# A change to a kernel

A Trainium2 kernel in Tile. Each change is traced through the code before it is run; then its result is given, and at the end why.

## The inputs

From the reference program:

~~~python
kernel_name = 'mk_gnn_ffn_d4_gnn_r8_32a928'
~~~

The reference program's inputs, by name, type and shape:

~~~text
x: float32 [256, 768]
src: int32 [4096]
dst: int32 [4096]
edge_type_3: int32 [4096]
L0_gnn_query_embs: float32 [8, 64, 768]
L0_gnn_W_rel1: float32 [3, 768, 768]
L0_gnn_W_root1: float32 [768, 768]
L0_gnn_b1: float32 [768]
L0_gnn_W_rel2: float32 [3, 768, 768]
L0_gnn_W_root2: float32 [768, 768]
L0_gnn_b2: float32 [768]
L0_gnn_Wg: float32 [768, 1536]
L0_gnn_bg: float32 [768]
L0_gnn_Wq: float32 [768, 1536]
L0_gnn_bq: float32 [768]
L0_ffn_g1: float32 [768]
L0_ffn_b1: float32 [768]
L0_ffn_g2: float32 [768]
L0_ffn_b2: float32 [768]
L0_ffn_Wr: float32 [768]
L0_ffn_br: float32 []
L0_ffn_Wq: float32 [768, 768]
L0_ffn_bq: float32 [768]
L0_ffn_Wk: float32 [768, 768]
L0_ffn_bk: float32 [768]
L0_ffn_Wv: float32 [768, 768]
L0_ffn_bv: float32 [768]
L0_ffn_Wo: float32 [768, 768]
L0_ffn_bo: float32 [768]
L0_ffn_Wm: float32 [768, 768]
L0_ffn_bm: float32 [768]
L0_ffn_W1: float32 [768, 384]
L0_ffn_bf1: float32 [384]
L0_ffn_W2: float32 [384, 768]
L0_ffn_bf2: float32 [768]
L1_gnn_W1: float32 [768, 1024]
L1_gnn_a_src1: float32 [4, 256]
L1_gnn_a_dst1: float32 [4, 256]
L1_gnn_b1: float32 [1024]
L1_gnn_g1: float32 [1024]
L1_gnn_be1: float32 [1024]
L1_gnn_Wr1: float32 [768, 1024]
L1_gnn_br1: float32 [1024]
L1_gnn_W2: float32 [1024, 768]
L1_gnn_a_src2: float32 [1, 768]
L1_gnn_a_dst2: float32 [1, 768]
L1_gnn_b2: float32 [768]
L1_gnn_g2: float32 [768]
L1_gnn_be2: float32 [768]
L1_gnn_Wr2: float32 [1024, 768]
L1_gnn_br2: float32 [768]
L1_ffn_Wr: float32 [8, 768]
L1_ffn_Wi: float32 [8, 384, 768]
L1_ffn_bi: float32 [8, 384]
L1_ffn_Wo: float32 [8, 768, 384]
L1_ffn_bo: float32 [8, 768]
L2_gnn_W1: float32 [1024, 768]
L2_gnn_att_src1: float32 [8, 128]
L2_gnn_att_dst1: float32 [8, 128]
L2_gnn_b1: float32 [1024]
L2_gnn_W2: float32 [768, 1024]
L2_gnn_att_src2: float32 [1, 768]
L2_gnn_att_dst2: float32 [1, 768]
L2_gnn_b2: float32 [768]
L2_ffn_gate_w: float32 [8, 768]
L2_ffn_gate_b: float32 [8]
L2_ffn_W1: float32 [8, 768, 768]
L2_ffn_B1: float32 [8, 768]
L2_ffn_W3: float32 [8, 768, 768]
L2_ffn_B3: float32 [8, 768]
L2_ffn_W2: float32 [8, 384, 768]
L2_ffn_B2: float32 [8, 768]
L2_ffn_Ws1: float32 [768, 768]
L2_ffn_Bs1: float32 [768]
L2_ffn_Ws3: float32 [768, 768]
L2_ffn_Bs3: float32 [768]
L2_ffn_Ws2: float32 [384, 768]
L2_ffn_Bs2: float32 [768]
L3_gnn_W: float32 [64, 64]
L3_gnn_attn_l: float32 [1, 12, 64]
L3_gnn_attn_r: float32 [1, 12, 64]
L3_gnn_W_res: float32 [64, 64]
L3_ffn_W_qkv: float32 [2304, 768]
L3_ffn_b_qkv: float32 [2304]
L3_ffn_W_gate: float32 [8, 768]
L3_ffn_b_gate: float32 [8]
L3_ffn_A: float32 [8, 16, 768]
L3_ffn_B_lora: float32 [8, 2304, 16]
L3_ffn_W_proj: float32 [768, 768]
L3_ffn_b_proj: float32 [768]
~~~

## The kernel

This version passes the check below. Parts that the changes do not touch are left out, as marked.

~~~python
from contextlib import ExitStack
import concourse.bass as bass
import concourse.tile as tile
from concourse import mybir
from concourse._compat import with_exitstack
from concourse.masks import make_identity
F32 = mybir.dt.float32
BF16 = mybir.dt.bfloat16
F16 = mybir.dt.float16
I32 = mybir.dt.int32
AF = mybir.ActivationFunctionType
OP = mybir.AluOpType
# ... lines 13 to 15 left out
P = 128
N = 256
# ... lines 18 to 22 left out
NB, LQ = 8, 64
RING, PIECE = 8, 3 * D
NPB = N // NB
EPS = 1e-5
BIG = 1e30
# ... lines 28 to 35 left out
COL_AT = {}
# ... lines 37 to 41 left out
SMALL_AT = {}
# ... lines 43 to 47 left out
def graph_ffn_stack_kernel(ctx: ExitStack, tc: tile.TileContext, a: dict, out: bass.AP):
    nc = tc.nc
    const = ctx.enter_context(tc.tile_pool(name="const", bufs=1))
    small = ctx.enter_context(tc.tile_pool(name="small", bufs=2))
    wpool = ctx.enter_context(tc.tile_pool(name="weights", bufs=RING))
    psum = ctx.enter_context(tc.tile_pool(name="psum", bufs=1, space=bass.MemoryType.PSUM))
    psacc = ctx.enter_context(tc.tile_pool(name="psacc", bufs=2, space=bass.MemoryType.PSUM))
    turn, side = [0], [0]
    def one_bank(tag, name):
        return psum.tile([P, 512], F32, tag=tag, name=name, bufs=2 if tag == "al" else 1)
    def bank(name="ps"):
        turn[0] += 1
        return one_bank(("al", "sd", "al", "qy")[turn[0] % 4], name)
    def side_bank(name):
        side[0] += 1
        return one_bank("sd" if side[0] % 3 == 1 else "al", name)
    def acc2(name="acc"):
        return psacc.tile([P, 2, 512], F32, tag="acc", name=name)
    def st(shape, name, dtype=F32, bufs=2):
        return small.tile(shape, dtype, tag=name, name=name, bufs=bufs)
# ... lines 68 to 77 left out
    def mm_t(ps, w, lo, xT, kcs, start=True, stop=True, fixed=False):
# ... lines 79 to 93 left out
    for i, n in enumerate(("src", "dst", "edge_type_3")):
# ... lines 95 to 99 left out
    def col(name, i):
        at = COL_AT[name] + i
        return cols[:, at:at + 1]
    qcols = const.tile([P, 2, KD], F32, name="qcols")
    for i, n in enumerate(("L0_ffn_bq", "L3_ffn_b_qkv")):
        nc.vector.tensor_scalar(qcols[:, i, :], cols[:, COL_AT[n]:COL_AT[n] + KD], QSCALE, None, op0=OP.mult)
    ident = const.tile([P, P], F32, name="ident")
    make_identity(nc, ident)
# ... lines 108 to 110 left out
    pin = tc.keep_in_program_order
    def moments(src, d, c, fixed=False, begin=None):
# ... lines 113 to 116 left out
        for j in range(2):
            if begin is not None:
# ... lines 119 to 130 left out
    def norm_fixed(src, dst, d, c, spread, g=None, b=None, then=None):
# ... lines 132 to 134 left out
        for j in range(2):
            hs = slice(j * w, (j + 1) * w)
            if g is None:
# ... lines 138 to 142 left out
            if then is not None:
                then(j)
    def norm(src, dst, d, c, g=None, b=None, spread=None):
        mv, rs = spread or spread_of(src, d, c)
        nc.vector.reciprocal(rs, rs)
        if g is None:
# ... lines 149 to 155 left out
    def turn_blocks(src, dst, c, ks, step=3, func=AF.Copy):
        for k in ks:
            ps = bank("ps_tr")[:, :step * P].rearrange("p (k n) -> p k n", k=step)
            for j in range(step):
                nc.tensor.transpose(ps[:, j, :], src[:, c, (k + j) * P:(k + j + 1) * P], ident)
            nc.scalar.activation(dst[:, k:k + step, c * P:(c + 1) * P], ps, func)
    def rank_mask(v, n, k, name):
        gt = st([P, NC, n, n], f"gt{n}")
        eq = st([P, NC, n, n], f"eq{n}")
        other = v[:, :, None, :].to_broadcast([P, NC, n, n])
        own = v[:, :, :, None].to_broadcast([P, NC, n, n])
        nc.vector.tensor_tensor(gt, other, own, OP.is_gt)
        nc.vector.tensor_tensor(eq, other, own, OP.is_equal)
        nc.vector.tensor_tensor(eq, eq, tri[:, None, :n, :n].to_broadcast([P, NC, n, n]), OP.mult)
# ... lines 170 to 175 left out
    def softmax8(v):
        m = st([P, NC], "sm_m")
        nc.vector.tensor_reduce(m, v, AX.X, OP.max)
        nc.vector.tensor_tensor(v, v, m[:, :, None].to_broadcast([P, NC, 8]), OP.subtract)
        nc.scalar.activation(v, v, AF.Exp)
    def normalize8(v):
# ... lines 182 to 184 left out
        nc.vector.tensor_tensor(v, v, s[:, :, None].to_broadcast([P, NC, 8]), OP.mult)
# ... lines 186 to 188 left out
        ps = bank("ps_router")
# ... lines 190 to 196 left out
    def attention(pool, qT, kT, v, ctxT):
        def weigh(hp):
            acc = acc2("lg_acc")
            lg = acc.rearrange("p j (c n) -> p j c n", c=NC)
            for c in range(NC):
                for j in range(2):
                    r = slice(j * 64, (j + 1) * 64)
                    nc.tensor.matmul(lg[:, j, c, :], qT[r, hp, c * P:(c + 1) * P], kT[r, hp, :], start=True, stop=True)
# ... lines 205 to 217 left out
        def mix(hp, pr):
            pt = pool.tile([P, 2, NC, N], F32, tag="at_pt", name="at_pt", bufs=2)
            for j in range(2):
                ps = bank("ps_pt").rearrange("p (k n) -> p k n", k=NC)
                for k in range(NC):
                    for c in range(NC):
                        nc.tensor.transpose(ps[:, k, c * P:(c + 1) * P], pr[:, j, c, k * P:(k + 1) * P], ident)
                (nc.vector.tensor_copy if j == 0 else nc.scalar.copy)(pt[:, j, :, :], ps)
# ... lines 226 to 231 left out
            nc.scalar.copy(ctxT[:, hp, :], ps)
        ahead = [weigh(0), weigh(1)]
        for hp in range(KD):
            mix(hp, ahead.pop(0))
            if hp + 2 < KD:
                ahead.append(weigh(hp + 2))
    def dots(pool, a2, xl, c, H, C, ws, heads):
        for h in heads:
            for w, r in enumerate(ws):
# ... lines 241 to 243 left out
    def gat(pool, xl, H, C, a2, cnt, neg, clamp, post, by_pair, ready=None, spread=None, fill=None, depth=6):
        heads = range(0, H, 2)
        units = [(h, d) for h in heads for d in range(NC)] if by_pair else [(h, d) for d in range(NC) for h in heads]
# ... lines 247 to 249 left out
        def source(h, d):
            if h in spreads:
                return
            if ready is not None:
                ready(h)
            spreads[h] = ps = one_bank("al", "ps_row").rearrange("p (k n) -> p k n", k=2)
            if spread is not None:
                spread(h, w, ps)
                return
            for j in range(w):
                for c in range(NC):
                    pin(nc.tensor.matmul(ps[:, j, c * P:(c + 1) * P], a2[:, 0, c, h + j:h + j + 1].to_broadcast([P, P]), ident,
# ... lines 262 to 269 left out
        def least(h, d):
            z = zs[h, d]
            m = st([P, 2], "gat_m", bufs=5)
            for j in range(w):
                pin(nc.vector.tensor_tensor_reduce(z[:, j, :], z[:, j, :], neg[:, d, :], -1.0, 3e38, OP.add, OP.min,
# ... lines 275 to 279 left out
        def counted(h, d):
# ... lines 281 to 283 left out
            for j in range(w):
                pin(nc.vector.tensor_tensor_reduce(z[:, j, :], z[:, j, :], cnt[:, d, :], 1.0, 0.0, OP.mult, OP.add,
                                                   accum_out=rs[d][:, h + j:h + j + 1]))
        def turn(h, d):
            tps[h, d] = ps = one_bank("sd" if units.index((h, d)) % 2 else "qy", "ps_pt").rearrange(
                "p (h s n) -> p h s n", h=2, s=NC)
            for j in range(w):
                for s in range(NC):
                    pin(nc.tensor.transpose(ps[:, j, s, :], zs[h, d][:, j, s * P:(s + 1) * P], ident))
        def keep(h, d):
            pts[h, d] = pt = pool.tile([P, 2, NC, P], F32, tag="gat_pt", name="gat_pt", bufs=3)
            pin(nc.scalar.copy(pt[:, :w], tps[h, d][:, :w]))
        def mix(h, d):
            if d not in accs:
                accs[d] = acc2("gat_acc")
            for lo in range(h * C, (h + w) * C, wide):
                i, at, j = lo // half, lo % half, lo // C - h
                for s in range(NC):
                    pin(nc.tensor.matmul(accs[d][:, i, at:at + wide], pts[h, d][:, j, s, :], xl[:, s, lo:lo + wide],
                                         start=s == 0, stop=s == NC - 1))
            if by_pair and (h + w) % (H // 2) == 0:
                due.append((d, range(h + w - H // 2, h + w)))
            elif not by_pair and h + w == H:
                due.append((d, range(H)))
# ... lines 308 to 312 left out
        ms, n = {}, len(units)
        for t in range(-3, n + 3):
            now, due = due, []
            if t + 3 < n:
                source(*units[t + 3])
            if 0 <= t + 2 < n:
                summed(*units[t + 2])
            if 0 <= t < n:
                ms[t] = least(*units[t])
                exps(*units[t], ms[t])
            if 0 <= t + 1 < n:
                leaky(*units[t + 1])
            if 0 <= t - 2 < n:
                keep(*units[t - 2])
            if 0 <= t - 1 < n:
                counted(*units[t - 1])
                turn(*units[t - 1])
            for args in now:
                settle(*args)
            if fill is not None:
                fill()
            if 0 <= t - 2 < n:
                mix(*units[t - 2])
        for args in due:
            settle(*args)
    def scaled(dst, acc, r, C, H, hs, d, plus):
# ... lines 339 to 342 left out
        for h in hs:
            i, at, s = h * C // half, h * C % half, slice(h * C, (h + 1) * C)
            pin(nc.vector.scalar_tensor_tensor(dst[:, d, s], acc[:, i, at:at + C], r[:, h:h + 1], plus[:, s],
                                               op0=OP.mult, op1=OP.add))
    def products(w, xT, kcs, m, put):
        h = m // 2
        for c in range(NC):
            acc = acc2("side_acc")
# ... lines 351 to 356 left out
    held = ctx.enter_context(tc.tile_pool(name="keep", bufs=1, space=bass.MemoryType.DRAM))
    def bias_store(pool, name, n, w):
        at, m = COL_AT[name], w * 8 * n
        ps = bank("ps_b")
        nc.tensor.transpose(ps[:m, :P], cols[:, at:at + m], ident)
# ... lines 362 to 386 left out
    with tc.tile_pool(name="g0", bufs=1) as g0, tc.tile_pool(name="g0t", bufs=2) as g0t, \
            tc.tile_pool(name="g0s", bufs=3) as g0s, tc.tile_pool(name="g0w", bufs=5) as g0w:
# ... lines 389 to 399 left out
        def z_of(w, hT, z, c, i, fixed=False):
            ps = acc2("ps_z")[:, 0, :384] if fixed else bank("ps_z")[:, :384]
# ... lines 402 to 406 left out
            nc.scalar.copy(z[:, c, i * 384:(i + 1) * 384], ps)
        ws = [load_w(a["L0_gnn_W_rel1"][r], "w_rel") for r in range(NREL)]
        w_root = load_w(a["L0_gnn_W_root1"], "w_root")
        qT = g0.tile([P, KD, NB * LQ], F32, name="qT")
        nc.sync.dma_start(qT, a["L0_gnn_qT"].rearrange("(c p) n -> p c n", p=P))
# ... lines 412 to 417 left out
        with tc.tile_pool(name="graph", bufs=1) as gp, tc.tile_pool(name="onehot", bufs=5) as oh:
# ... lines 419 to 430 left out
            accs = [acc2(f"cnt_acc{s}") for s in range(NC)]
            last = NE // P - 1
            for e in range(NE // P):
                src1 = oh.tile([P, N], BF16, name="src1")
                nc.vector.tensor_scalar(src1, iota_h[:, :N], idf[:, 0, e:e + 1], None, op0=OP.is_equal)
                key1 = oh.tile([P, NREL * N], BF16, name="key1")
                nc.vector.tensor_scalar(key1, iota_h, key[:, e:e + 1], None, op0=OP.is_equal)
# ... lines 438 to 448 left out
            deg = acc2("deg")
# ... lines 450 to 465 left out
            for d in range(NC):
                for s in range(NC):
                    nc.tensor.transpose(ps[:, d, s * P:(s + 1) * P], allT[:, s, d * P:(d + 1) * P], ident)
# ... lines 469 to 475 left out
        sela = gt.tile([P, 8, LQ], BF16, name="sela")
        selb = gt.tile([P, 2, 8, LQ], BF16, name="selb")
        nc.vector.tensor_copy(sela[0:64], ident[0:64, None, 0:64].to_broadcast([64, 8, LQ]))
        nc.vector.tensor_copy(sela[64:P], ident[64:P, None, 64:P].to_broadcast([64, 8, LQ]))
        id16 = ident[64:P, 64:P].rearrange("p (t n) -> p t n", t=4)
# ... lines 481 to 483 left out
        for i in range(2):
            nc.vector.tensor_copy(selb[0:64, i], ident[0:64, None, 0:64].to_broadcast([64, 8, LQ]))
            nc.vector.tensor_copy(selb[64:P, i], nodes[64:P, i * 8:(i + 1) * 8, None].to_broadcast([64, 8, LQ]))
        steps, pending = [0], []
        def later(n, *fns):
            pending.append((steps[0] + n, fns))
# ... lines 490 to 495 left out
        def split3(ps, name, then):
            t = g0s.tile([P, 576], F32, tag="stg", name=name)
            parts = t.bitcast(BF16).rearrange("p (s d) -> p s d", s=3)
            later(0, lambda: pin(nc.scalar.copy(parts[:, 0, :], ps)))
            later(1, lambda: pin(nc.vector.tensor_tensor(ps, ps, parts[:, 0, :], OP.subtract)))
            later(6, lambda: pin(nc.scalar.copy(parts[:, 1, :], ps)))
            later(7, lambda: pin(nc.vector.tensor_tensor(parts[:, 2, :], ps, parts[:, 1, :], OP.subtract)))
            later(7, lambda: then(parts))
        def q_terms(w, c, i):
            fs = slice(i * 384, (i + 1) * 384)
            ps = side_bank("ps_qg")[:, :384]
            for k in range(KD):
                pin(nc.tensor.matmul(ps, qT[:, k, c * P:(c + 1) * P], w(k, i * 384, (i + 1) * 384),
# ... lines 509 to 544 left out
        def alpha_nodes(w, hT, c):
            al_ps[c] = [one_bank("al", "ps_alpha")[:, :384] for _ in range(2)]
            for i in range(2):
                for k in range(KD):
                    pin(nc.tensor.matmul(al_ps[c][i], hT[:, k, c * P:(c + 1) * P], w(k, i * 384, (i + 1) * 384),
                                         start=k == 0, stop=False))
                    yield
        blended = set()
        def z_beside(w, hT, c, i, put):
            ps = one_bank("sd", "ps_z")[:, :384]
            for k in range(KD):
                while (c, k // 2) not in blended:
                    yield
                pin(nc.tensor.matmul(ps, hT[:, k, c * P:(c + 1) * P], w(k, i * 384, (i + 1) * 384),
                                     start=k == 0, stop=k == KD - 1))
                if k == KD - 1:
                    later(1, lambda: put(i, ps))
                yield
        def put_here(z):
            return lambda i, ps: pin(nc.scalar.copy(z[:, i * 3:(i + 1) * 3, :], ps.rearrange("p (o n) -> p o n", o=3)))
        def put_away(stored):
            def put(i, ps):
                t = g0s.tile([P, 576], F32, tag="stg", name="z_half")[:, :384]
                pin(nc.scalar.copy(t, ps))
                nc.sync.dma_start(stored[i], t)
            return put
        summed = {}
        def pause(n):
            for _ in range(n):
                yield
        def alpha_gates(w, qiT, c, first=0, last=KD):
            for f in range(first, last):
                while not all((b, f) in summed and steps[0] >= summed[b, f] + 5 for b in range(c * 4, c * 4 + 4)):
                    yield
                for i in range(2):
                    pin(nc.tensor.matmul(al_ps[c][i], qiT[:, f, c * P:(c + 1) * P], w(f, i * 384, (i + 1) * 384),
                                         start=False, stop=f == KD - 1))
                    yield
        def blend(hT, qiT, nT, qy, c):
            cs = slice(c * P, (c + 1) * P)
            als = []
            def take():
                for i in range(2):
                    als.append(g0s.tile([P, 576], F32, tag="stg", name="al")[:, :384])
# ... lines 589 to 598 stand in the diff
                    tag = "sd" if c == 0 or t == 0 else "al"
                    sg.append(one_bank(tag, "ps_blend")[:, :256].rearrange("p (k n) -> p k n", k=2))
                    for k in range(2):
                        o = t * 2 + k
                        pin(nc.tensor.transpose(sg[0][:, k, :], als[o // 3][:, (o % 3) * P:(o % 3 + 1) * P], ident))
                    pin(nc.scalar.activation(th, qiT[:, ks, cs], AF.Tanh))
                def weigh(t=t, th=th, old=old, new=new, sg=sg):
                    pin(nc.vector.tensor_tensor(new, th, old, OP.subtract))
                    for k in range(2):
                        pin(nc.scalar.activation(sg[0][:, k, :], sg[0][:, k, :], AF.Sigmoid,
                                                 bias=col("L0_gnn_bq", t * 2 + k)))
                def mix(th=th, old=old, new=new, sg=sg, t=t):
                    pin(nc.vector.tensor_tensor(th, sg[0], new, OP.mult))
                    pin(nc.vector.tensor_tensor(new, th, old, OP.add))
                    blended.add((c, t))
                later(first + gap * t, turn_up)
                later(first + gap * t + (c == 0), weigh)
                later(first + gap * t + 2 * (c == 0), mix)
            return iter(())
        def residual(hT, c):
            acc = acc2("ps_h")
            for o in range(KD):
                pin(nc.tensor.transpose(acc[:, o // 3, o % 3 * P:(o % 3 + 1) * P], hT[:, o, c * P:(c + 1) * P], ident))
            def take(j):
                xs = x[:, c, j * 384:(j + 1) * 384]
                pin(nc.vector.tensor_tensor(xs, acc[:, j, :384], xs, OP.add))
            return take
        def run(*gens):
            for g in gens:
                for _ in g:
                    steps[0] += 100
                    flush()
                steps[0] += 100
                flush()
        def chained(*makers):
            for make in makers:
                yield from make()
        z0 = None
        for layer in range(2):
            summed.clear()
            blended.clear()
            bias = ("L0_gnn_b1", "L0_gnn_b2")[layer]
            if layer == 0:
                run(q_terms(w_gb, 0, 0), q_terms(w_gb, 0, 1))
            gT = feature_tile("gT")
            for o in range(KD):
                ps = bank("ps_rgcn")[:, :N]
                mm_t(ps, w_root, o * P, hT, KD, stop=False)
                for r in range(NREL):
                    for s in range(NC):
                        z = zs[r][:, s, o * P:(o + 1) * P] if z0 is None or r or s else z0[:, o, :]
# ... lines 650 to 652 left out
            wa = load_w(a["L0_gnn_WqAT"], "w_qa")
            wb = load_w(a["L0_gnn_WqBT"], "w_qb")
            qiT = g0.tile([P, KD, N], F32, tag="qiT", name="qiT")
            nT = feature_tile("nT")
            qy = one_bank("qy", "ps_qy")
            if layer == 0:
                ws = [load_w(a["L0_gnn_W_rel2"][r], "w_rel") for r in range(NREL)]
                z0, z1 = qiT[:, :, :P], dram.tile([2, P, 384], F32, tag="z1", name="z1", bufs=1)
                run(q_terms(w_gb, 1, 0))
                side[0] = 0
                beside = chained(lambda: q_terms(w_gb, 1, 1), lambda: node_terms(w_ga, gT, 1, 0),
                                 lambda: q_terms(w_gb, 2, 0), lambda: q_terms(w_gb, 3, 0),
                                 lambda: node_terms(w_ga, gT, 1, 1), lambda: q_terms(w_gb, 2, 1),
                                 lambda: q_terms(w_gb, 3, 1), lambda: pause(2), lambda: alpha_nodes(wa, gT, 0),
                                 lambda: alpha_gates(wb, qiT, 0), lambda: blend(gT, qiT, nT, qy, 0),
                                 lambda: pause(2), lambda: alpha_nodes(wa, gT, 1),
                                 lambda: z_beside(ws[0], nT, 0, 0, put_here(z0)), lambda: alpha_gates(wb, qiT, 1, 0, 1),
                                 lambda: z_beside(ws[0], nT, 0, 1, put_here(z0)), lambda: alpha_gates(wb, qiT, 1, 1, 2),
                                 lambda: z_beside(ws[1], nT, 0, 0, put_away(z1)), lambda: alpha_gates(wb, qiT, 1, 2, 3),
                                 lambda: z_beside(ws[1], nT, 0, 1, put_away(z1)), lambda: alpha_gates(wb, qiT, 1, 3))
            else:
                run(node_terms(w_ga, gT, 1, 0))
                side[0] = 0
                beside = chained(lambda: node_terms(w_ga, gT, 1, 1), lambda: pause(10), lambda: alpha_nodes(wa, gT, 0),
                                 lambda: alpha_gates(wb, qiT, 0), lambda: blend(gT, qiT, nT, qy, 0),
                                 lambda: pause(3), lambda: alpha_nodes(wa, gT, 1), lambda: alpha_gates(wb, qiT, 1))
            def form(b, f):
                fs = slice(f * P, (f + 1) * P)
                g = wtile("gate", (NPB, LQ))
                for u in range(2):
                    acc = acc2("gate_acc")
                    for i in range(2):
                        pin(nc.tensor.matmul(acc[:, i, :], ga[:, b, fs], sela, start=True, stop=False))
                        pin(nc.tensor.matmul(acc[:, i, :], gb[0:112, u, b, fs], selb[0:112, i], start=False, stop=True))
                    steps[0] += 1
                    next(beside, None)
                    if layer == 0 and u and n >= half * KD - 2:
                        next(beside, None)
                    flush()
                    pin(nc.scalar.activation(g[:, u * 16:(u + 1) * 16, :].rearrange("p n l -> p (n l)"),
                                             acc.rearrange("p a n -> p (a n)"), AF.Sigmoid, bias=bg[:, f:f + 1]))
                return g
# ... lines 695 to 723 stand in the diff
            if layer == 0:
                zs = [wtile("z", (NC, D)) for _ in range(NREL)]
                more = [(2, 0, 1)] + [(r, 1, i) for r in range(NREL) for i in range(2)]
                z_of(ws[2], hT, zs[2], 0, 0, True)
            for _ in beside:
                steps[0] += 1
                flush()
            if layer == 0:
                for i in range(2):
                    nc.sync.dma_start(zs[1][:, 0, i * 384:(i + 1) * 384], z1[i])
                w_root = load_w(a["L0_gnn_W_root2"], "w_root")
                w_ga = load_w(a["L0_gnn_WgAT"], "w_ga")
            while pending:
                steps[0] += 1
                flush()
            blend(gT, qiT, nT, qy, 1)
            while pending or more:
                steps[0] += 1
                flush()
                if more and not pending:
                    r, c, i = more.pop(0)
                    z_of(ws[r], hT, zs[r], c, i, True)
        ends = residual(hT, 1)
        gate_ctx.close()
    rel_ctx.close()
    rows = ctx.enter_context(tc.tile_pool(name="rows", bufs=5))
    masks = ctx.enter_context(tc.tile_pool(name="masks", bufs=1))
    cnt = masks.tile([P, NC, N], F32, name="cnt")
    nc.sync.dma_start(cnt, kept)
    neg = masks.tile([P, NC, N], F32, name="neg")
    cnt1 = masks.tile([P, NC, N], F32, name="cnt1")
    neg1 = masks.tile([P, NC, N], F32, name="neg1")
    def wide(name):
        return masks.tile([P, 2048], F32, tag="wide", name=name)
    def normed():
        return wide("xn")[:, :NC * D].rearrange("p (c d) -> p c d", c=NC)
    def row(name):
        src = a[name]
        t = rows.tile([P, 1024], F32, tag="row", name="row")[:, :src.shape[0]]
        nc.gpsimd.dma_start(t, src.partition_broadcast(P))
        return t
    with tc.tile_pool(name="f0", bufs=4) as f0, tc.tile_pool(name="f0t", bufs=5) as f0t, \
            tc.tile_pool(name="f0a", bufs=3) as f0a:
# ... lines 767 to 782 left out
        before = f0a.tile([P, NC, N], F32, name="before", bufs=1)
        for c in range(NC):
            bi = f0a.tile([P, N], I32, name="before_i", bufs=1)
            nc.gpsimd.iota(bi, pattern=[[1, N]], base=-c * P, channel_multiplier=-1)
            nc.vector.tensor_scalar(before[:, c, :], bi, 0.0, None, op0=OP.is_lt)
        ps = bank("ps_score")[:, :N]
        for k in range(KD):
            nc.tensor.matmul(ps, col("L0_ffn_Wr", k).to_broadcast([P, P]), nT[:, k, :], start=k == 0, stop=k == KD - 1)
        sc = f0a.tile([P, N], F32, name="sc", bufs=1)
        at = SMALL_AT["L0_ffn_br"]
        nc.scalar.activation(sc, ps, AF.Sigmoid, bias=smalls[:, at:at + 1])
# ... lines 794 to 796 left out
        wcol = f0a.tile([P, NC], F32, name="wcol", bufs=1)
        for c in range(NC):
            t1 = f0a.tile([P, N], F32, name="t1", bufs=2)
            t2 = f0a.tile([P, N], F32, name="t2", bufs=2)
            nc.vector.tensor_tensor(t1[:, :P], sc[:, c * P:(c + 1) * P], ident, OP.mult)
            nc.vector.tensor_reduce(own[:, c:c + 1], t1[:, :P], AX.X, OP.add)
            nc.vector.tensor_scalar(t1, sc, own[:, c:c + 1], None, op0=OP.is_lt)
            nc.vector.scalar_tensor_tensor(t2, sc, own[:, c:c + 1], before[:, c, :], op0=OP.is_equal, op1=OP.mult)
            nc.vector.tensor_tensor(t1, t1, t2, OP.add)
            nc.vector.tensor_reduce(mask[:, c:c + 1], t1, AX.X, OP.add)
        top = float(max(1, int(round(0.15 * N))))
        nc.vector.tensor_scalar(keep, mask, top, None, op0=OP.is_ge)
        nc.vector.tensor_scalar(mask, mask, top, None, op0=OP.is_lt)
        tot = st([P, 1], "sc_tot")
        nc.vector.tensor_reduce(tot, sc, AX.X, OP.add)
        nc.vector.tensor_scalar(tot, tot, 1e-6, None, op0=OP.add)
        nc.vector.reciprocal(tot, tot)
        nc.vector.tensor_scalar(wcol, own, tot, None, op0=OP.mult)
        ps = bank("ps_pool")
        for f in range(KD):
            for c in range(NC):
                nc.tensor.matmul(ps[:, f:f + 1], nrm[:, c, f * P:(f + 1) * P], wcol[:, c:c + 1],
                                 start=c == 0, stop=c == NC - 1)
        pooled = f0a.tile([P, KD], F32, name="pooled", bufs=1)
        nc.vector.tensor_copy(pooled, ps[:, :KD])
        aT, kT = tr("aT"), tr("kT")
        for dst, wn in ((aT, "L0_ffn_Wq"), (kT, "L0_ffn_Wk")):
            w = load_w(a[wn], "w_qk")
            for o in range(KD):
                ps = bank("ps_qk")[:, :N]
                mm_t(ps, w, o * P, nT, KD)
                if dst is aT:
                    nc.scalar.activation(dst[:, o, :], ps, AF.Identity, bias=qcols[:, 0, o:o + 1], scale=QSCALE)
                else:
                    nc.scalar.activation(dst[:, o, :], ps, AF.Identity, bias=col("L0_ffn_bk", o))
        v = nat("v")
        w = load_w(a["L0_ffn_Wv"], "w_v")
        bv = row("L0_ffn_bv")
        for c in range(NC):
            acc = acc2("v_acc")
            mm_n(acc, w, nT, KD, c, D)
            nc.vector.tensor_tensor(halves(v[:, c, :]), acc[:, :, :384], halves(bv), OP.add)
        cT = tr("cT")
        attention(f0a, aT, kT, v, cT)
        nc.vector.tensor_scalar(neg, cnt, 0.0, -BIG, op0=OP.is_equal, op1=OP.mult)
        nc.vector.tensor_copy(cnt1, cnt)
        for d in range(NC):
            nc.vector.tensor_tensor(cnt1[:, d, d * P:(d + 1) * P], cnt[:, d, d * P:(d + 1) * P], ident, OP.add)
        nc.vector.tensor_scalar(neg1, cnt1, 0.0, -BIG, op0=OP.is_equal, op1=OP.mult)
        mT = tr("mT")
        for f in range(KD):
            nc.vector.scalar_tensor_tensor(mT[:, f, :], sc, pooled[:, f:f + 1], nT[:, f, :], op0=OP.mult, op1=OP.add)
        hh, ao = nat("hh"), nat("ao")
        w = load_w(a["L0_ffn_Wo"], "w_o")
        bo, bm = row("L0_ffn_bo"), row("L0_ffn_bm")
        for c in range(NC):
            acc = acc2("o_acc")
            mm_n(acc, w, cT, KD, c, D)
            nc.vector.tensor_tensor(halves(ao[:, c, :]), acc[:, :, :384], halves(bo), OP.add)
            nc.vector.tensor_scalar(ao[:, c, :], ao[:, c, :], mask[:, c:c + 1], None, op0=OP.mult)
            nc.vector.tensor_tensor(ao[:, c, :], ao[:, c, :], hs[:, c, :], OP.add)
            nc.vector.scalar_tensor_tensor(ao[:, c, :], bm, keep[:, c:c + 1], ao[:, c, :], op0=OP.mult, op1=OP.add)
        w = load_w(a["L0_ffn_Wm"], "w_m")
        n2, n2T = nat("n2"), tr("n2T")
        g_row, b_row = row("L0_ffn_g2"), row("L0_ffn_b2")
        accs = []
        for c in range(NC):
            accs.append(acc2("m_acc"))
            mm_n(accs[c], w, mT, KD, c, D)
        for c in range(NC):
            def add(j):
                js = slice(j * 384, (j + 1) * 384)
                pin(nc.vector.scalar_tensor_tensor(hh[:, c, js], accs[c][:, j, :384], keep[:, c:c + 1], ao[:, c, js],
                                                   op0=OP.mult, op1=OP.add))
            norm_fixed(hh, n2, D, c, root(moments(hh, D, c, True, add), True), g_row, b_row,
                       lambda j: turn_blocks(n2, n2T, c, [j * 3]))
        w = load_w(a["L0_ffn_W1"], "w_f1")
        fT = tr("fT")
        for o in range(3):
            ps = bank("ps_f1")[:, :N]
            mm_t(ps, w, o * P, n2T, KD)
            nc.scalar.activation(fT[:, o, :], ps, AF.Gelu, bias=col("L0_ffn_bf1", o))
        w = load_w(a["L0_ffn_W2"], "w_f2")
        bf2 = row("L0_ffn_bf2")
        for c in range(NC):
            nc.vector.tensor_tensor(hh[:, c, :], hh[:, c, :], bf2, OP.add)
            nc.vector.tensor_tensor(x[:, c, :], x[:, c, :], hh[:, c, :], OP.add)
        xn = normed()
        for c in range(NC):
            acc = acc2("f2_acc")
            mm_n(acc, w, fT, 3, c, D)
            nc.vector.tensor_tensor(halves(x[:, c, :]), acc[:, :, :384], halves(x[:, c, :]), OP.add)
            norm(x, xn, D, c)
    def plan(tiles):
        base, room, jump, more = [0] * 8, [0] * 8, [0] * 8, []
        for u, parts in enumerate(tiles):
            at = u * P
            for r, first, n in parts:
                if first == 0:
                    base[r] = at
                assert base[r] + first == at
                room[r] += n
                at += n
        for r in range(8):
            if room[r] < min(N, 2 * N // (r + 1)):
                jump[r] = (len(tiles) + len(more)) * P - room[r] - base[r]
                more.append(r)
        return base, room, jump, more
    def ranked(pool, mask):
        def tmp(shape, name, dtype=F32):
            return pool.tile(shape, dtype, name=name)
        ps = bank("ps_pos")
# ... lines 909 to 916 left out
        total = known[:, 16:24]
        gt, eq = tmp([P, 8, 8], "rank_gt"), tmp([P, 8, 8], "rank_eq")
        other = total[:, None, :].to_broadcast([P, 8, 8])
        own = total[:, :, None].to_broadcast([P, 8, 8])
        nc.vector.tensor_tensor(gt, other, own, OP.is_gt)
        nc.vector.tensor_tensor(eq, other, own, OP.is_equal)
# ... lines 923 to 927 left out
        nc.vector.scalar_tensor_tensor(is_r, rank[:, None, :].to_broadcast([P, 8, 8]), float(P),
                                       by_128[:, :, None].to_broadcast([P, 8, 8]), op0=OP.mult, op1=OP.is_equal)
        nc.vector.tensor_tensor(gt, is_r, by_128[:, None, :].to_broadcast([P, 8, 8]), OP.mult)
# ... lines 931 to 933 left out
        return known[:, :16].rearrange("p (c e) -> p c e", c=NC), total, is_r, who
    def dispatch(pool, plan_t, mask, before, total, is_r):
# ... lines 936 to 938 left out
        for i in range(3):
            nc.vector.tensor_tensor(q[:, i], is_r.rearrange("p r e -> p e r"),
                                    plan_t[:, i, None, :].to_broadcast([P, 8, 8]), OP.mult)
        of = tmp([P, 3, 8], "of_expert")
        nc.vector.tensor_reduce(of, q, AX.X, OP.add)
        full = tmp([P, 8], "over_e")
        nc.vector.tensor_tensor(full, total, of[:, 1], OP.is_gt)
# ... lines 946 to 949 left out
        base, room, jump = (of[:, i, None, :].to_broadcast([P, NC, 8]) for i in range(3))
        v = tmp([P, NC, 8], "row_v")
        nc.vector.tensor_tensor(v, before, room, OP.is_ge)
        nc.vector.tensor_tensor(v, v, jump, OP.mult)
        nc.vector.tensor_tensor(v, v, base, OP.add)
        nc.vector.tensor_tensor(v, v, before, OP.add)
# ... lines 956 to 964 left out
        def rest(cw, first, n):
            weights = tmp([P, NC, 2], "row_w")
            for i, t in enumerate((lo, hi)):
                nc.vector.tensor_tensor(t, t, ends[:, :, i, None].to_broadcast([P, NC, 8]), OP.is_equal)
# ... lines 969 to 972 left out
            mix = neg1.rearrange("p c (j n) -> p c j n", j=2)
            mixT = [cnt1[:, u, :] for u in range(n)]
            for u in range(n):
                for c in range(NC):
                    for j in range(2):
                        nc.vector.tensor_scalar(mix[:, c, j, :], count_up[:, u * P:(u + 1) * P], rel[:, c, j:j + 1],
                                                weights[:, c, j:j + 1], op0=OP.is_equal, op1=OP.mult)
                nc.vector.tensor_tensor(mix[:, :, 0, :], mix[:, :, 0, :], mix[:, :, 1, :], OP.add)
                ps = bank("ps_mix")[:, :N]
                for c in range(NC):
                    nc.tensor.transpose(ps[:, c * P:(c + 1) * P], mix[:, c, 0, :], ident)
                nc.scalar.copy(mixT[u], ps)
# ... lines 985 to 993 left out
        nc.vector.tensor_tensor(t, is_r[:72], sel[:, None, :].to_broadcast([72, 8, 8]), OP.mult)
# ... lines 995 to 997 left out
    def find(pool, places, first, n, name):
        hot = wide("hot").bitcast(BF16).rearrange("p (q m) -> p q m", q=4)[:, :, :n * P]
        for c in range(NC):
            for j in range(2):
                nc.vector.tensor_scalar(hot[:, c * 2 + j, :], count_up[:, :n * P], float(first), places[:, c, j:j + 1],
                                        op0=OP.add, op1=OP.is_equal)
        ps = bank("ps_slot")
# ... lines 1005 to 1008 left out
        slots = pool.tile([P, n], I32, name=name)
# ... lines 1010 to 1020 left out
    def tile_t(pool, xg, name):
        t = pool.tile([P, KD, P], F32, name=name)
        for k in range(0, KD, 3):
            ps = bank("ps_xg")[:, :384].rearrange("p (k n) -> p k n", k=3)
            for j in range(3):
                pin(nc.tensor.transpose(ps[:, j, :], xg[:, (k + j) * P:(k + j + 1) * P], ident))
            nc.scalar.copy(t[:, k:k + 3, :], ps)
        return t
    def first_rows(pool, places, name):
        at = pool.tile([P, NC, P], F32, name="first_at")
        for c in range(NC):
            nc.vector.tensor_scalar(at[:, c, :], count_up[:, :P], places[:, c, 0:1], None, op0=OP.is_equal)
            nc.vector.scalar_tensor_tensor(at[:, c, :], count_up[:, :P], places[:, c, 1:2], at[:, c, :],
                                           op0=OP.is_equal, op1=OP.add)
        t = pool.tile([P, KD, P], F32, name=name)
        for k in range(0, KD, 3):
            ps = bank("ps_xg")[:, :384].rearrange("p (k n) -> p k n", k=3)
            for j in range(3):
                for c in range(NC):
                    pin(nc.tensor.matmul(ps[:, j, :], xn[:, c, (k + j) * P:(k + j + 1) * P], at[:, c, :],
                                         start=c == 0, stop=c == NC - 1))
            nc.scalar.copy(t[:, k:k + 3, :], ps)
        return t
    def by_parts(ps, parts, xT, k, ws, lo, hi, start, stop):
        at = 0
        for r, _, n in parts:
            pin(nc.tensor.matmul(ps[at:at + n, :], xT[:, k, at:at + n], ws[r](k, lo, hi), start=start, stop=stop))
            at += n
    def down_tile(gT, ws, parts, y):
        for i in range(2):
# ... lines 1051 to 1053 left out
            nc.scalar.copy(y[:, i * 384:(i + 1) * 384], ps)
    def add_rows(gathered, ys, rows, weights, last=None):
        table = ys.rearrange("u p d -> (u p) d")
        for c in range(NC):
            for j in range(2):
                y = gathered("yg") if last is None or c * j == 0 else last
# ... lines 1060 to 1079 left out
    def pick(pool, is_e, parts):
        t = pool.tile([72, P], BF16, name="own")
        at = 0
        for r, _, n in parts:
            nc.vector.tensor_copy(t[:, at:at + n], is_e[:, r:r + 1].to_broadcast([72, n]))
            at += n
        return t
    def turned(pool, g):
        gT = pool.tile([P, 3, P], F32, name="g_turned")
        ps = bank("ps_g")[:, :384].rearrange("p (k n) -> p k n", k=3)
        for k in range(3):
            pin(nc.tensor.transpose(ps[:, k, :], g[:, k * P:(k + 1) * P], ident))
        nc.scalar.copy(gT, ps)
        return gT
    def finish(pool, to, gT, ws, parts):
        y = pool.tile([P, D], F32, tag="y", name="y")
        down_tile(gT, ws, parts, y)
        if to is not None:
# ... lines 1098 to 1101 left out
    def stream(pieces, held_by_others):
        loaded, freed, rings, at = {}, set(), {"w": [None] * (RING - len(held_by_others)) + held_by_others}, [0]
        freed.add(None)
        def pump(upto=None):
            while at[0] < len(pieces if upto is None else pieces[:upto]):
                key, ring, bufs, load = pieces[at[0]]
# ... lines 1108 to 1111 left out
                keys.append(key)
                at[0] += 1
# ... lines 1114 to 1122 left out
    results = [held.tile([len(t) + len(plan(t)[3]), P, D], F32, name=f"ys{i}") for i, t in enumerate((TILES1, TILES2))]
# ... lines 1124 to 1128 left out
    def constants(pool):
        zero = pool.tile([P, D], F32, name="zero")
        nc.gpsimd.memset(zero, 0.0)
        for i, tiles in enumerate((TILES1, TILES2)):
            more = results[i][len(tiles) - MIXED[i]:]
            nc.gpsimd.dma_start(more.rearrange("u p d -> p u d"), zero[:, None, :].to_broadcast([P, more.shape[0], D]))
            for j, values in enumerate(plan(tiles)[:3]):
                for r, value in enumerate(values):
# ... lines 1137 to 1139 left out
        for g in range(3):
            r = slice(g * 32, g * 32 + 8)
            nc.vector.tensor_copy(sel[r], ident[r, g * 32:g * 32 + 8])
# ... lines 1143 to 1155 left out
    with tc.tile_pool(name="g1", bufs=1) as g1, tc.tile_pool(name="g1a", bufs=2) as g1a:
# ... lines 1157 to 1169 left out
        for c in range(NC):
            acc = acc2("xl_acc")
            mm_n(acc, w, h0T, KD, c, hc)
            for i in range(2):
                nc.scalar.copy(xl[:, c, i * 512:(i + 1) * 512], acc[:, i, :])
# ... lines 1175 to 1179 left out
        def put(c, acc):
            nc.scalar.copy(halves(r1[:, c, :]), acc)
# ... lines 1182 to 1189 left out
        gat(g1a, xl, 4, 256, a2, cnt1, neg1, OP.add, post, False, fill=fill, depth=5,
# ... lines 1191 to 1202 left out
        for c in range(NC):
            turn_chunk(h1, h1T, 8, c)
            acc = acc2("xl2_acc")
            mm_n(acc, w, h1T, 8, c, D)
            nc.scalar.copy(halves(xl2[:, c, :]), acc[:, :, :384])
# ... lines 1208 to 1227 left out
        gat(g1a, xl2, 1, D, a2, cnt1, neg1, OP.add, post, False, fill=fill, depth=5,
# ... lines 1229 to 1236 left out
    def weights_t(pool, cw, n, name):
        cwT = pool.tile([n, N], F32, name=name)
        nc.vector.memset(cwT, 1.0)
        ps = bank("ps_cw")
        for c in range(NC):
            nc.tensor.transpose(ps[:8, c * P:(c + 1) * P], cw[:, c, :], ident)
        nc.vector.tensor_copy(cwT[:8, :], ps[:8, :N])
        return cwT
    with tc.tile_pool(name="f1", bufs=1) as f1, tc.tile_pool(name="f1a", bufs=2) as f1a:
# ... lines 1246 to 1254 left out
        before, total, is_r, who = ranked(f1, mask)
# ... lines 1256 to 1263 left out
        places, is_e, over, rest = dispatch(f1, plans[0], mask, before, total, is_r)
# ... lines 1265 to 1274 left out
        def up(xgT, parts, own):
            ps = acc2("up_acc")[:, 0, :384]
# ... lines 1277 to 1284 left out
        for u, parts in enumerate(TILES1):
# ... lines 1286 to 1293 left out
        with tc.If(count > 0, preferred_fallthrough_block=False):
            slots = find(f1, places, len(TILES1) * P, len(more), "slots1_more")
            for j, r in enumerate(more):
# ... lines 1297 to 1310 left out
        for u, parts in enumerate(TILES1):
# ... lines 1312 to 1320 left out
            if last is not None:
# ... lines 1322 to 1324 left out
            if last is not None:
# ... lines 1326 to 1330 left out
        for c in range(NC):
            accs.append(acc2("moe_acc"))
# ... lines 1333 to 1338 left out
    with tc.tile_pool(name="g2", bufs=1) as g2, tc.tile_pool(name="g2a", bufs=2) as g2a:
# ... lines 1340 to 1348 left out
        for c in range(NC):
            acc = acc2("xl3_acc")
            mm_n(acc, w, xT, KD, c, hc)
            for i in range(2):
                nc.scalar.copy(xl[:, c, i * 512:(i + 1) * 512], acc[:, i, :])
# ... lines 1354 to 1358 left out
        gat(g2a, xl, 8, 128, a2, cnt, neg, OP.add, post, True,
# ... lines 1360 to 1370 left out
        for c in range(NC):
            acc = acc2("xl4_acc")
            mm_n(acc, w, h1T, 8, c, D)
            nc.scalar.copy(halves(xl2[:, c, :]), acc[:, :, :384])
# ... lines 1375 to 1380 left out
        gat(g2a, xl2, 1, D, a2, cnt, neg, OP.add, post, False,
            ready=lambda h: dots(g2a, a2, xl2, 1, 1, D, (asrc, adst), (0,)))
    heads3 = ctx.enter_context(tc.tile_pool(name="late", bufs=1)).tile([P, KD, P + 4], F32, name="heads3")
    def diagonal(t, name):
        for j in range(2):
            js = slice(j * 64, (j + 1) * 64)
            if len(t.shape) == 3:
                nc.gpsimd.dma_start(t[js, :, js], a[name][:, None, :].to_broadcast([64, t.shape[1], 64]))
            else:
                nc.gpsimd.dma_start(t[js, js], a[name])
    def rows_of_heads():
        for i, n in enumerate(("L3_gnn_attn_l", "L3_gnn_attn_r")):
# ... lines 1393 to 1398 left out
    with tc.tile_pool(name="f2", bufs=1) as f2, tc.tile_pool(name="f2a", bufs=2) as f2a:
# ... lines 1400 to 1408 left out
        def up(o, w1, w3, xT, n, b1, b3, gT, between):
            p1, p3 = (bank(f"ps_e{i}")[:, :2 * n].rearrange("p (k n) -> p k n", k=2) for i in range(2))
            for ps, w in ((p1, w1), (p3, w3)):
                for j in range(2):
                    mm_t(ps[:, j, :], w, j * 384 + o * P, xT, KD, fixed=True)
                if ps is p1 and between is not None:
# ... lines 1415 to 1433 left out
        at = SMALL_AT["L2_ffn_gate_b"]
        s8 = st([P, NC, 8], "s8")
        nc.vector.tensor_tensor(s8, cw, smalls[:, None, at:at + 8].to_broadcast([P, NC, 8]), OP.add)
# ... lines 1437 to 1440 left out
        nc.vector.tensor_scalar(gneg, gm, 1.0, BIG, op0=OP.subtract, op1=OP.mult)
        s4 = s8.rearrange("p c (g j) -> p (c g) j", g=4)
        for t, op in ((gm, OP.mult), (gneg, OP.add)):
            nc.vector.tensor_tensor(s4, s4, t.rearrange("p c g -> p (c g)")[:, :, None].to_broadcast([P, NC * 4, 2]), op)
# ... lines 1445 to 1452 left out
        def load(r, kind, ring=None):
# ... lines 1454 to 1462 left out
            if ring is not None:
# ... lines 1464 to 1466 left out
        for parts in TILES2:
            for kind in ("10", "11", "30", "31", "2"):
                for r, first, _ in parts:
                    if first == 0:
                        pieces.append(((r, kind), *(("d", DOWN) if kind == "2" else ("w", RING)),
                                       lambda r=r, kind=kind: load(r, kind)))
        pieces.append((("s", "2"), "w", RING, lambda: load("s", "2")))
# ... lines 1474 to 1483 left out
        for u, parts in enumerate(TILES2):
# ... lines 1485 to 1492 left out
        def up_tile(acc, xgT, parts, n, own, ks, u=None):
# ... lines 1494 to 1497 left out
            for k in ks:
                for i in range(2):
                    by_parts(acc[:, i, :384], parts, xgT, k, ws, i * 384, (i + 1) * 384, False, k == KD - 1)
                if k % 3 == 2 and u is not None:
# ... lines 1502 to 1511 left out
        def first_factor(acc):
            h = f2a.tile([P, 2, 384], F32, tag="h2", name="h2")
            nc.scalar.copy(h, acc[:, :, :384])
            return h
        count = nc.values_load(over[0:1, 0:1], min_val=0, max_val=1, **UNCHECKED)
        with tc.If(count > 0, preferred_fallthrough_block=False):
            slots = find(f2, places, len(TILES2) * P, len(more), "slots2_more")
            for j, r in enumerate(more):
# ... lines 1520 to 1523 left out
                for n in range(2):
                    acc = acc2("more_acc")
# ... lines 1526 to 1545 left out
        res3 = cnt1[:, 1, :P]
        for u, parts in enumerate(TILES2):
# ... lines 1548 to 1556 left out
            acc = acc2("up1_acc")
            up_tile(acc, now, parts, 0, own, range(6), u)
            h = first_factor(acc)
            if last is not None:
# ... lines 1561 to 1563 left out
            acc = acc2("up3_acc")
            up_tile(acc, now, parts, 1, own, range(3), u)
            if last is not None:
# ... lines 1567 to 1573 left out
        for c in range(NC):
            accs.append(acc2("moe2_acc"))
# ... lines 1576 to 1579 left out
    with tc.tile_pool(name="g3", bufs=1) as g3, tc.tile_pool(name="g3a", bufs=2) as g3a:
# ... lines 1581 to 1586 left out
        def heads_of(c):
            acc = acc2("ft_acc")
# ... lines 1589 to 1595 left out
            pin(nc.scalar.copy(ft[:, c, :].rearrange("p (i k f) -> p i k f", i=2, k=3), v[:, :, :, :P]))
        def residual_of(c):
            acc = acc2("res_acc")
# ... lines 1599 to 1601 left out
            pin(nc.scalar.copy(halves(res[:, c, :]), acc[:, :, :384]))
        heads_of(0)
        pieces = [(heads_of, 1), (residual_of, 0), (residual_of, 1)]
        def spread(h, w, ps):
            for j in range(w):
                pin(nc.tensor.matmul(ps[:, j, :], heads3[:, h // 2, P + j:P + j + 1].to_broadcast([P, P]), xT[:, h // 2, :],
# ... lines 1608 to 1620 left out
        gat(g3a, ft, 12, 64, a2, cnt, neg, OP.max, post, True, spread=spread)
        xn = last_xn
    with tc.tile_pool(name="f3", bufs=1) as f3, tc.tile_pool(name="f3a", bufs=3) as f3a:
# ... lines 1624 to 1630 left out
        at = SMALL_AT["L3_ffn_b_gate"]
        nc.vector.tensor_tensor(cw, cw, smalls[:, None, at:at + 8].to_broadcast([P, NC, 8]), OP.add)
# ... lines 1633 to 1638 left out
        ps = bank("ps_ad").rearrange("p (c n) -> p c n", c=4)
# ... lines 1640 to 1642 left out
        for c in range(NC):
            nc.vector.tensor_tensor(ad[:, c, :].rearrange("p (e r) -> p e r", e=8),
                                    ps[:, c, :].rearrange("p (e r) -> p e r", e=8),
                                    cw[:, c, :, None].to_broadcast([P, 8, 16]), OP.mult)
        adT = f3.tile([P, N], F32, name="adT")
        ps = bank("ps_adT")[:, :N]
        for c in range(NC):
            nc.tensor.transpose(ps[:, c * P:(c + 1) * P], ad[:, c, :], ident)
        nc.scalar.copy(adT, ps)
        aT = f3.tile([P, KD, N], F32, name="aT6")
        kT = f3.tile([P, KD, N], F32, name="kT6")
        for i, dst in enumerate((aT, kT)):
# ... lines 1655 to 1667 left out
        for c in range(NC):
            acc = acc2("v3_acc")
# ... lines 1670 to 1680 left out
        for c in range(NC):
            nc.vector.tensor_tensor(x[:, c, :], x[:, c, :], bp, OP.add)
            acc = acc2("p_acc")
# ... lines 1684 to 1686 left out
def _laid_out(inputs):
# ... lines 1688 to 1702 left out
    a["L0_gnn_qT"] = i["L0_gnn_query_embs"].reshape(NB * LQ, D).T
# ... lines 1704 to 1743 left out
~~~

## The check

Each version is built for the chip and then run in the instruction-level simulator with its race detector on. The run must end, and the outputs must be finite and agree with the reference within bounds. A version can fail by a data race, a semaphore race, a deadlock, NaN or inf, wrong values, a read of memory that it has not written, or a refusal by the build. The simulator fills memory that was never written with NaN and refuses most reads of bytes that still belong to an earlier tile. Tile gives a tile its slot at its first write; tiles of one tag take their slots in the order in which the code first writes them, while other ready work may be reordered; a deadlock over slots is found when the kernel is built. The race detector takes semaphore waits and drains, with what follows from them, as order. Queue order serves between TensorE's matmuls and transposes, except in the row-tile case below; on another engine it does not order a compute instruction's write after an earlier compute instruction's read, whatever the distance. It also counts as data races, when nothing orders them, two engines on one PSUM bank and 32-partition quadrant, reads included; two matmuls from different row tiles of one tiling mode into one bank and quadrant; and two Pool instructions in which different Q7 cores both read or both write the same 16 partitions, the cores being counted from each operand's start partition. A wait on an engine's compute instruction covers its earlier compute instructions. Most reads of SBUF or PSUM bytes last written under another tensor's name are refused, padding included.

## Change 1, to the kernel above

~~~diff
--- before.py
+++ after.py
@@ -589,10 +589,11 @@
                     pin(nc.scalar.copy(als[i], al_ps[c][i]))
             first, gap = ((2, 3) if layer == 0 else (3, 9)) if c == 0 else (2, 0)
             later(1, take)
+            ths = g0s.tile([P, 576], F32, tag="stg", name="th") if c == 0 else None
             for t in range(3):
                 ks = slice(t * 2, t * 2 + 2)
                 at = 256 if c == 0 or t != 1 else 0
-                th = qy[:, at:at + 256].rearrange("p (k n) -> p k n", k=2)
+                th = (qy[:, at:at + 256] if ths is None else ths[:, :256]).rearrange("p (k n) -> p k n", k=2)
                 old, new = hT[:, ks, cs], nT[:, ks, cs]
                 sg = []
                 def turn_up(t=t, th=th, ks=ks, sg=sg):
@@ -695,29 +696,51 @@
             def total(b, f, g):
                 pin(nc.vector.tensor_reduce(qiT[:, f, b * NPB:(b + 1) * NPB], g, AX.X, OP.add))
                 summed[b, f] = steps[0]
+            def product(b, f, g):
+                q = qT[:, f, b * LQ:(b + 1) * LQ]
+                pin(nc.gpsimd.tensor_tensor(g, g, q[:, None, :].to_broadcast([P, NPB, LQ]), OP.mult))
+            asides = [0]
+            def put_aside(b, f):
+                q_ps = qy[:, asides[0] % 4 * LQ:(asides[0] % 4 + 1) * LQ]
+                asides[0] += 1
+                pin(nc.scalar.copy(q_ps, qT[:, f, b * LQ:(b + 1) * LQ]))
+                return q_ps
+            def whole(b, f, g, q_ps):
+                pin(nc.vector.tensor_tensor(g, g, q_ps[:, None, :].to_broadcast([P, NPB, LQ]), OP.mult))
+                total(b, f, g)
+            def folded(b, f, g, after=5):
+                ps = []
+                def add(j):
+                    if j == 0:
+                        ps.append(acc2("ps_fold")[:, 0, :256] if after == 2 else one_bank("sd", "ps_fold")[:, :256])
+                    for i in range(2):
+                        k = j * 2 + i
+                        pin(nc.tensor.matmul(ps[0], ident, g[:, :, k * 8:(k + 1) * 8], start=k == 0, stop=k == 7))
+                for j in range(4):
+                    later(after + j, lambda j=j: add(j))
+                later(after + 5, lambda: total(b, f, ps[0].rearrange("p (n l) -> p n l", n=NPB)))
             half = NB // 2
             units = [(b, f) for b in range(half) for f in range(KD)]
             units += [(b, f) for f in range(KD) for b in range(half, NB)]
             waiting, before = [], None
-            for n, (b, f) in enumerate(units):
-                q = qT[:, f, b * LQ:(b + 1) * LQ]
-                if n % 3 == 2:
-                    at = (n // 3) % 4 * LQ
-                    q_ps = qy[:, at:at + LQ]
-                    pin(nc.scalar.copy(q_ps, q))
-                g = form(b, f)
+            for n, u in enumerate(units):
+                q_ps = put_aside(*u) if n % 3 == 2 else None
+                g = form(*u)
                 if n % 3 != 2:
-                    pin(nc.gpsimd.tensor_tensor(g, g, q[:, None, :].to_broadcast([P, NPB, LQ]), OP.mult))
-                    waiting.append((b, f, g))
+                    product(*u, g)
+                    if layer == 1 and n % 3 == 1 and (n // 3 % 5 in (1, 4) or n == 46):
+                        folded(*u, g, 2 if n == 46 else 5)
+                    else:
+                        waiting.append((*u, g))
                     continue
-                late, waiting = waiting, []
+                late, waiting = waiting + [None], []
                 if before is not None:
                     total(*before)
                 total(*late[0])
-                pin(nc.vector.tensor_tensor(g, g, q_ps[:, None, :].to_broadcast([P, NPB, LQ]), OP.mult))
-                total(b, f, g)
+                whole(*u, g, q_ps)
                 before = late[1]
-            total(*before)
+            if before is not None:
+                total(*before)
             hT, more = nT, []
             if layer == 1:
                 start = moments(x, D, 0, True, residual(hT, 0))
~~~

### Trace

1. Inventory of the diff.
- Hunk 1: `ths` is a new tile of pool `g0s`, tag "stg" (3 slots), 2304 bytes per partition, for `c == 0` only. `th` moves there from `qy[:, 256:512]`. For `c == 1`, `th` stays in `qy`.
- Hunk 2: `product`, `put_aside` and `whole` wrap the old Pool, ScalarE and VectorE instructions. `folded` adds eight fp32 matmuls with `ident` into 256 columns of a PSUM tile, tag "sd" (1 slot) or "acc" (2 slots), then a reduce over 8 elements.
- Loop: in layer 1, units with `n % 3 == 1` and `n // 3 % 5 in (1, 4)`, plus n == 46, go through `folded`. `waiting + [None]` and the `before is not None` test go with it.

2. Is the SBUF `th` legal and ordered? The Tanh goes SBUF to SBUF. `tensor_tensor(new, th, old)` has two SBUF inputs from partition 0. `tensor_tensor(th, sg[0], new)` has one PSUM input. All three `t` share the same 256 columns. In layer 0 `turn_up` comes at 2, 5, 8 and `mix` at 4, 7, 10, so each use ends before the next Tanh. In layer 1 the same holds with 3/5, 12/14, 21/23.

3. Does "stg" run out? `take` writes `als[0]` and `als[1]`, and the first Tanh writes `ths`: three tiles for three slots. The next layer 0 writer is `put_away`, in `z_beside(ws[1], ...)`, after `pause(2)`, twelve `alpha_nodes` steps and two `z_beside` halves. The last `turn_up` and `mix` are at 8 and 10. The slots are back by then.

4. `put_aside`: `asides[0] % 4 * LQ` yields 0, 64, 128, 192, as `(n // 3) % 4 * LQ` did. The copy still precedes `form`, and `whole` follows it. Same order.

5. Arithmetic of `folded`: for k = 0..7, `g[:, :, k*8:(k+1)*8]` is [P, 32, 8], 256 columns, 1024 bytes of one bank. `start=k == 0`, `stop=k == 7` make one accumulation group. Column (n, l) sums g at l, l+8, ..., and reducing 8 gives the sum over 64. A flat output against a shaped moving operand already occurs in `acc[:, i, :]` with `sela`. Values are right.

6. The list logic. Group 3, 4, 5 in layer 1: `waiting` holds unit 3, `late` is [3, None], `before` becomes None. The next group skips `before`. Group 45, 46, 47 ends with None, and the guard covers the final `total`. Closed by `if before is not None`.

7. Which units fold? n = 4, 13, 19, 28, 34, 43 (n // 3 = 1, 4, 6, 9, 11, 14) and 46. `form` adds two steps, so after unit n the count is 2(n+1), counted from the loop start. With `after` = 5, the adds come at 2n+7 to 2n+10 and `total` at 2n+12. Intervals on "sd": n=4: 15 to 20; 13: 33 to 38; 19: 45 to 50; 28: 63 to 68; 34: 75 to 80; 43: 93 to 98. Unit 46 uses "acc".

8. Who else holds the single "sd" bank in layer 1? `node_terms(w_ga, gT, 1, 1)` starts with `side[0] = 0`; its body is left out. If it is like `q_terms`, six matmuls and then `split3` with offsets up to 7, the bank is done near step 13 or 14, before 15. The printed lines do not settle that. The other holder is printed: `turn_up` of `blend` for c = 0 takes `tag = "sd" if c == 0 or t == 0`.

9. When is `blend` called? `alpha_gates(wb, qiT, 0)` waits for `steps[0] >= summed[b, f] + 5` for b = 0..3.
- f=0: last unit 18, total at n=20, step 42; matmuls at 47, 48.
- f=1: unit 19 is now folded, total at 50; matmuls at 55, 56.
- f=2: unit 20, 42; at 57, 58.
- f=3: unit 21, total at 48; at 59, 60.
- f=4: unit 22 is `before`, total at n=26, step 54; at 61, 62.
- f=5: unit 23, 48; at 63, 64.

`alpha_nodes` ends about step 28, so a moderate change in the hidden `node_terms` does not move this. `blend` is called at step 65.

10. Blend in layer 1 has `first, gap` = 3, 9. `turn_up` / `weigh` / `mix`: 68/69/70, 77/78/79, 86/87/88, each holding "sd" from `turn_up` to `mix`.

11. First meeting, step 68: the `total` of unit 28 and `turn_up` t=0 are both due. The total was appended at step 58, `turn_up` at 65. `flush` is left out; if it runs `pending` in list order, the total goes first and the bank is released. No failure follows here from printed lines.

12. Second meeting, unit 34: add 0 writes its "sd" tile at step 75, add 1 follows at 76. At 77 `turn_up` t=1 pins transposes into a fresh "sd" tile. Adds 2 and 3 come at 77 and 78, the reduce at 80. Does order at equal steps rescue it? No: even with add 2 before `turn_up`, add 3 is still a step later, and the reduce three later.

13. The cycle: the transposes need the only "sd" slot, which the fold tile keeps until its reduce. The reduce needs add 3. Add 3 is a TensorE instruction pinned behind the transposes by `pin = tc.keep_in_program_order`. Nothing breaks this. A late shift in `flush` by one step moves both sides later. Escape would need `blend` at step 68 or later, while the printed conditions give 65.

14. Remaining places. For t=2, 86 to 88 clears 80 and 93. Unit 46 has adds at 96 to 99 and reduce at 101 on "acc", which has two slots. `form(47)` needs two "acc" tiles at steps 95 and 96, the first released by its sigmoid; the drain loop `for _ in beside` or `while pending` issues the rest. But `residual(hT, 0)` comes between with one more "acc" tile: fold tile plus one makes two. No cycle there. The fold's `g` from unit 4 is read until step 18, a few units later.

15. Weighing. The SBUF move, the sums and the list handling hold up. The certain fault is the "sd" slot in layer 1 at unit 34 against blend's t=1, in pinned TensorE order on every schedule. It should be found when the kernel is built, as a deadlock over slots. The uncertainty is in the unseen bodies of `flush` and `node_terms`.

Verdict before the run: it deadlocks (chance of passing: 22 in 100).

### Result

The version deadlocked.

~~~text
DeadlockException: Deadlock detected!
Tile router_w_8003 (needed by I-8004, InstDMACopy from kernel.py::188) is waiting for a slot of tag 'router_w' (without tag= or offset=, a tile's tag is its name) of pool 'small' (bufs=2); all of that tag's slots are held by router_w_4409, router_w_5890.
Tile ps_blend_2801 (needed by I-2802, InstMatmult from kernel.py::604) is waiting for a slot of tag 'sd' of pool 'psum' (bufs=1); all of that tag's slots are held by ps_fold_2779.
Tile w_v_3_3319 (needed by I-3320, InstDMACopy from kernel.py::71) is waiting for a slot of tag 'w' of pool 'weights' (bufs=8); all of that tag's slots are held by w_qa_3_2073, w_qb_0_2075, w_qb_3_2077, w_qk_0_3212, w_qk_0_3264, w_qk_3_3214, w_qk_3_3266, w_v_0_3317.
If the tiles on a line above must be live at the same time, raise bufs= for their tag or give some of them another tag.
  line 1763, in kernel: with tile.TileContext(nc) as tc:
~~~

## Trying a fix

Steps 12 and 13 found it: `ps_blend_2801` is the tile of `turn_up` at t=1, waiting for the one "sd" slot. `ps_fold_2779` is unit 34's fold tile, still owed adds pinned behind the transposes. The `router_w` and `w` lines likely follow from it.

~~~diff
--- before.py
+++ after.py
@@ -709,9 +709,9 @@
                 pin(nc.vector.tensor_tensor(g, g, q_ps[:, None, :].to_broadcast([P, NPB, LQ]), OP.mult))
                 total(b, f, g)
-            def folded(b, f, g, after=5):
+            def folded(b, f, g, after=5, paired=False):
                 ps = []
                 def add(j):
                     if j == 0:
-                        ps.append(acc2("ps_fold")[:, 0, :256] if after == 2 else one_bank("sd", "ps_fold")[:, :256])
+                        ps.append(acc2("ps_fold")[:, 0, :256] if paired else one_bank("sd", "ps_fold")[:, :256])
                     for i in range(2):
                         k = j * 2 + i
@@ -730,5 +730,5 @@
                     product(*u, g)
                     if layer == 1 and n % 3 == 1 and (n // 3 % 5 in (1, 4) or n == 46):
-                        folded(*u, g, 2 if n == 46 else 5)
+                        folded(*u, g, 2 if n == 46 else 5, n in (34, 46))
                     else:
                         waiting.append((*u, g))
~~~

Unit 34 no longer takes "sd", so blend's t=1 gets it at step 77. From step 75 to 80 the fold holds one of two "acc" slots; each `form` half uses the other, freed by its sigmoid, so no cycle arises. Unit 43 starts at 93, after t=2 ends at 88. The steps stay the same. The risks left are the tie at step 68, which rests on the left-out `flush`, and a later fault that this deadlock hid. Chance of passing: 86 in 100.

The patched version passed the check.

The run confirms the repair under the simulator; the patched version was not run on a chip. All seven units still fold in layer 1, with adds and totals at their old steps. It gives up one "acc" slot from step 75 to 80, so `form` has less room to overlap there. The run shows that the tie at step 68, open because `flush` is left out, does no harm here.

## Why change 1 failed

The release of a tile of a one-slot tag must not depend on pinned work that stands, on any engine, behind work that needs the next holder's tile. Here `pin` fixes that order and `bufs=1` the slot count; no add may then stand behind the next holder's transposes. Before the change no such fold tile existed in the loop: the reduce read `g` in SBUF directly, so blend's tiles met no half-finished holder on TensorE.

On a chip. The build stops while the instructions are being ordered, so no program exists and nothing reaches a chip.

The trace in hindsight. The verdict was right, by the right cause: steps 12 and 13 decided it. The intervals, and `blend` at 65, recount correctly.

Step 13 is false in "Escape would need `blend` at step 68 or later": `blend` at 67 puts t=1 at 79, already behind add 3 at 78, and `blend` at 59 puts t=0, 1 and 2 at 62, 71 and 80, outside the adds of units 28 (63 to 66) and 34 (75 to 78).

Step 11 leaned on the unseen `flush` order without need: unit 28's adds end at 66, before the transposes at 68, and its `total` runs on VectorE, ahead of the `mix` at 70 that needs those transposes. Steps 8, 9 and 15 rested partly on the left-out `node_terms` and `flush`; the failing run and the patched version's pass, which changed only unit 34's bank, bear the conclusion out.

To carry over. When deferred, pinned TensorE work is spread over steps and keeps a tile of a one-slot tag, list the step of its first and last matmul, and check that no other user of that tag first writes its tile between them. Check also that the read that releases the tile is not pinned, on its own engine, behind work that needs the other user's tile.
